# A change to a kernel

A Trainium2 kernel in raw Bass. Each change is traced through the code before it is run; then its result is given, and at the end why.

## The inputs

The reference program's inputs, by name, type and shape:

~~~text
L0_attn_x: float32 [2, 512, 512]
L0_attn_in_proj_w: float32 [18560, 512]
L0_attn_conv_w: float32 [10240, 1, 4]
L0_attn_conv_b: float32 [10240]
L0_attn_dt_bias: float32 [128]
L0_attn_A_log: float32 [128]
L0_attn_D: float32 [128]
L0_attn_norm_w: float32 [8192]
L0_attn_out_proj_w: float32 [512, 8192]
L0_ffn_W: float32 [512, 512]
L0_ffn_b: float32 [512]
L0_ffn_A: float32 [16, 16, 512]
L0_ffn_B: float32 [16, 512, 16]
L0_ffn_probs: float32 [16]
~~~

## The kernel

This version passes the check below. Parts that the changes do not touch are left out, as marked.

~~~python
from contextlib import ExitStack
import numpy as np
import concourse.bass as bass
from concourse import mybir
F32 = mybir.dt.float32
F32R = mybir.dt.float32r
ALU = mybir.AluOpType
ACT = mybir.ActivationFunctionType
BATCH, SEQ, HID = 2, 512, 512
HEADS, HEAD_DIM, STATE, GROUPS, TAPS = 128, 64, 128, 8, 4
INTER = HEADS * HEAD_DIM
P = 128
CHUNKS = SEQ // P
KT = HID // P
UNITS = INTER // GROUPS // P
PAIR = P // HEAD_DIM
GH = HEADS // GROUPS
TILES = 2 + 2 * UNITS
B_TILE, C_TILE = 4, 5
X_TILE = [2 * q if q < 2 else 2 * q + 2 for q in range(UNITS)]
CONVS = 2 + UNITS
CONV_OF = {t: m for m, t in enumerate(sorted([B_TILE, C_TILE] + X_TILE))}
STEPS = BATCH * GROUPS
NORM_EPS = 1e-5
DT_MAX = 100.0
MASKED = -1e30
RAW, SPLIT, OUT_RAW = 6, 3, 4
def reached(eng, semaphore, value):
# ... lines 29 to 74 stand in the diff
        sb = lambda name, shape, dt=F32: ctx.enter_context(nc.sbuf_tensor(name, shape, dt))
        sem = lambda name: ctx.enter_context(nc.semaphore(name))
        xt = sb("xt", [P, TB, HID])
        xn = sb("xn", [P, 2, HID])
# ... lines 79 to 85 stand in the diff
        big = lambda name: sb(name, [P, TB, P])
        z, small, one_plus, logged, dt, sum_a, sum_b, grown, decay = (
            big(n) for n in ("z", "small", "one_plus", "logged", "dt", "sum_a", "sum_b", "grown", "decay"))
        chunk_decay = sb("chunk_decay", [P, BATCH, CHUNKS])
# ... lines 90 to 96 stand in the diff
        dve, act = sem("dve"), sem("act")
        std_ready, xn_ready, turned, high_ready, low_ready = (
            sem(n) for n in ("std_ready", "xn_ready", "turned", "high_ready", "low_ready"))
        wdt_ready, dt_product, abs_ready, exp_ready, one_ready, log_ready = (
            sem(n) for n in ("wdt_ready", "dt_product", "abs_ready", "exp_ready", "one_ready", "log_ready"))
        a_ready, sums_ready, grown_ready, dt_ready = (
            sem(n) for n in ("a_ready", "sums_ready", "grown_ready", "dt_ready"))
        table_turned, table_ready, lora_ready, lora_product = (
            sem(n) for n in ("table_turned", "table_ready", "lora_ready", "lora_product"))
        stats_ready = sem("stats_ready")
        block = ctx.enter_context(nc.Block())
        @block.sync
        def _(sp):
            for b in range(BATCH):
                tb = slice(b * CHUNKS, (b + 1) * CHUNKS)
                sp.dma_start(xt[:, tb], x_tokens[:, tb]).then_inc(x_in[b], 16)
            sp.dma_start(dtb[:], dt_bias).then_inc(small_in, 16)
            sp.dma_start(alog[:], a_log).then_inc(small_in, 16)
            sp.dma_start(wdt[:].rearrange("p k f -> p (k f)"), w_dt).then_inc(small_in, 16)
            sp.dma_start(la[:], lora_a.rearrange("(k p) d -> p k d", p=P)).then_inc(dense_in, 16)
            sp.dma_start(lb[:], lora_b.rearrange("(k p) d -> p k d", p=P)).then_inc(dense_in, 16)
# ... lines 118 to 127 stand in the diff
              .then_inc(stored, 16)
            sp.wait_ge(grown_ready, 1)
            sp.dma_start(by_head(grown_dram), grown[:].rearrange("p (b c) l -> p b (c l)", b=BATCH))\
              .then_inc(stored, 16)
            sp.wait_ge(grown_ready, 2)
            sp.dma_start(chunk_dram.rearrange("(b g) (h c) -> (g h) b c", b=BATCH, c=CHUNKS), chunk_decay[:])\
              .then_inc(stored, 16)
            for kind in range(3):
                sp.wait_ge(table_ready, 2 * (kind + 1))
                for b in range(BATCH):
                    halves = table_dram[b * 2 * GROUPS:(b + 1) * 2 * GROUPS]
# ... lines 139 to 145 stand in the diff
            pool.memset(ident[:], 0.0).then_inc(ident_ready, 1)
            pool.memset(mean_col[:], 1.0 / (INTER // GROUPS)).then_inc(ident_ready, 1)
            pool.memset(eps_col[:], NORM_EPS).then_inc(ident_ready, 1)
            pool.wait_ge(ident_ready, 1)
            pool.affine_select(out=ident[:], in_=ident[:], compare_op=ALU.not_equal, fill=1.0, base=0,
                               pattern=[[-1, P]], channel_multiplier=1).then_inc(ident_ready, 1)
        @block.tensor
        def _(pe):
            pe.wait_ge(ident_ready, 4)
            for tb in range(TB):
                pe.wait_ge(xn_ready, tb + 1)
                if tb >= 4:
                    pe.wait_ge(low_ready, tb - 3)
                for k in range(KT):
# ... lines 160 to 166 stand in the diff
                    pe.matmul(bank[4 + b][:], wdt_high[:, k], low[:, k], start=False, stop=False)
                    mm = pe.matmul(bank[4 + b][:], wdt_low[:, k], high[:, k], start=False, stop=(k == KT - 1))
                mm.then_inc(dt_product, 1)
            pe.wait_ge(lora_ready, ER)
            for k in range(KT):
                for r in range(ER):
                    mm = pe.matmul(bank[k][:], la[:, r, k * P:(k + 1) * P], lb[:, r], start=(r == 0), stop=(r == ER - 1))
                mm.then_inc(lora_product, 1)
            pe.wait_ge(abs_ready, 1)
            for kind, (src, ready, count) in enumerate(((dt, dt_ready, 1), (sum_b, sums_ready, 1),
                                                       (decay, grown_ready, 3))):
                pe.wait_ge(ready, count)
                for b in range(BATCH):
                    to = bank[(4 + 2 * kind + b) % 8]
                    if kind == 2:
                        pe.wait_ge(lora_ready, ER + KT)
                    for c in range(CHUNKS):
                        mm = pe.transpose(to[:, c * P:(c + 1) * P], src[:, b * CHUNKS + c], ident[:])
                    mm.then_inc(table_turned, 1)
        @block.scalar
        def _(s):
            s.wait_ge(small_in, 48)
            s.activation(wdt_high[:], wdt[:], ACT.Copy).then_inc(wdt_ready, 1)
            s.wait_ge(ident_ready, 4)
            for b in range(BATCH):
                s.wait_ge(stats_ready, b + 1)
# ... lines 193 to 199 stand in the diff
            s.activation(a_neg[:], alog[:], ACT.Exp).then_inc(a_ready, 1)
            s.wait_ge(one_ready, 1)
            s.activation(small[:], z[:], ACT.Abs).then_inc(abs_ready, 1)
            s.wait_ge(abs_ready, 1)
            s.activation(small[:], small[:], ACT.Exp, scale=-1.0).then_inc(exp_ready, 1)
            s.wait_ge(one_ready, 2)
            s.activation(logged[:], one_plus[:], ACT.Ln).then_inc(log_ready, 1)
            s.wait_ge(sums_ready, 1)
            s.activation(grown[:], sum_b[:], ACT.Exp).then_inc(grown_ready, 1)
            s.wait_ge(grown_ready, 1)
            s.activation(chunk_decay[:].rearrange("p b c -> p (b c)"), grown[:, :, P - 1], ACT.Copy)\
             .then_inc(grown_ready, 1)
            for i in range(TB):
                last = s.activation(decay[:, i], sum_b[:, i], ACT.Exp, bias=sum_b[:, i, P - 1:P], scale=-1.0)
            last.then_inc(grown_ready, 1)
        @block.vector
        def _(v):
            done = [0]
            def link(op):
                done[0] += 1
                op.then_inc(dve, 1)
                v.wait_ge(dve, done[0])
            for b in range(BATCH):
                v.wait_ge(x_in[b], 16)
                for tb in range(b * CHUNKS, (b + 1) * CHUNKS):
                    link(v.bn_stats(stats[:, tb], xt[:, tb]))
                    last = v.bn_aggr(moments[:, tb], stats[:, tb])
                    if tb % CHUNKS < CHUNKS - 1:
                        link(last)
                last.then_inc(stats_ready, 1)
            v.wait_ge(stats_ready, 2)
            v.wait_ge(std_ready, 2)
            link(v.reciprocal(rstd[:], std[:]))
            v.wait_ge(small_in, 48)
# ... lines 234 to 240 stand in the diff
                                high[:, :, at].bitcast(F32), ALU.subtract).then_inc(low_ready, 1)
            for tb in range(TB):
                if tb >= 2:
                    v.wait_ge(turned, tb - 1)
                v.tensor_scalar(xn[:, tb % 2], xt[:, tb], moments[:, tb, 0:1], rstd[:, tb:tb + 1],
                                ALU.subtract, ALU.mult).then_inc(xn_ready, 1)
# ... lines 247 to 282 left out
            for k in range(KT):
                v.wait_ge(lora_product, k + 1)
                v.tensor_tensor(dense[:, k], bank[k][:], wd[:, k], ALU.add).then_inc(lora_ready, 1)
            for i in range(3 * BATCH):
                kind, b = i // BATCH, i % BATCH
# ... lines 288 to 295 stand in the diff
    state_bank = bank[6]
    carry_bank = bank[7]
    out_banks = (diag_bank[0], diag_bank[1], carry_bank, state_bank)
    LATER = CHUNKS - 1
    H_SLOTS = 4
    with ExitStack() as ctx:
        sb = lambda name, shape, dt=F32: ctx.enter_context(nc.sbuf_tensor(name, shape, dt))
        sem = lambda name: ctx.enter_context(nc.semaphore(name))
        raw = sb("raw", [P, RAW, KT, P])
        w_high, w_low = sb("w_high", [P, SPLIT, KT, P], F32R), sb("w_low", [P, SPLIT, KT, P], F32R)
# ... lines 306 to 308 left out
        sums = sb("sums", [P, 2, PAIR, CHUNKS, P])
        scores = sb("scores", [P, 2, PAIR, CHUNKS, P])
        grown = sb("grown_rows", [P, 2, LATER, P])
        gate = sb("gate", [P, H_SLOTS, SEQ])
        hs = sb("hs", [P, H_SLOTS, SEQ])
# ... lines 314 to 318 left out
        bc_conv = sb("bc_conv", [P, 2, SEQ])
# ... lines 320 to 326 left out
        raw_in = [sem(f"raw_in{i}") for i in range(RAW)]
        out_raw_in = [sem(f"out_raw_in{i}") for i in range(OUT_RAW)]
        sums_in = [sem(f"sums_in{i}") for i in range(2)]
# ... lines 330 to 336 stand in the diff
         diag_done, states_added, state_link, state_ready, carried, skip_added, carry_scaled, y_sum, y_ready,
         y_high_ready, y_low_ready, squared, out_high_ready, out_low_ready) = (
            sem(n) for n in ("gate_ready", "hs_ready", "turned", "xdt_ready", "xdecay_ready", "diff_ready",
                             "masked", "exp_ready", "scores_ready", "diag_done", "states_added", "state_link",
                             "state_ready", "carried", "skip_added", "carry_scaled", "y_sum", "y_ready",
                             "y_high_ready", "y_low_ready", "squared", "out_high_ready", "out_low_ready"))
        square_added = sem("square_added")
        bc_silu, b_turned, b_tok_ready, bc_product, bc_ready, var_done, std_ready, rstd_ready = (
# ... lines 345 to 350 stand in the diff
            if u is None:
                return []
            x = X_TILE[u[2]]
            return [(u[0], u[1], t) for t in ([B_TILE, C_TILE] if bc and u[2] == 2 else []) + [x, x + 1]]
# ... lines 355 to 358 left out
        HALF = UNITS // 2
# ... lines 360 to 363 left out
        def _(sp):
# ... lines 365 to 380 left out
            def body(this, nxt):
                for j in range(UNITS):
# ... lines 383 to 397 left out
                    if u := unit(this, nxt, j + 1):
                        step, g, q = u
                        reached(sp, y_sum, step * UNITS + q - 1)
                        rows = grown_dram[step * UNITS + q].rearrange("(r n) -> r n", r=PAIR)
                        for r in range(PAIR):
                            sp.dma_start(grown[r * HEAD_DIM:(r + 1) * HEAD_DIM, q % 2].rearrange("p c l -> p (c l)"),
                                         rows[r, P:].partition_broadcast(HEAD_DIM)).then_inc(grown_in[q % 2], 16)
                    if u := unit(this, nxt, j + 3):
                        step, g, q = u
                        reached(sp, out_low_ready, step * UNITS + q + 1 - OUT_RAW)
# ... lines 408 to 436 stand in the diff
                reached(pe, w_low_ready, n + 1)
                last, before = (step, t - 3) if t >= 3 else (step - 1, t - 3 + TILES)
                if before in CONV_OF:
# ... lines 440 to 457 stand in the diff
                        pe.wait_ge(xdecay_ready, u + 1)
                        reached(pe, state_ready, u)
                        if j == 0:
                            pe.wait_ge(b_tok_ready, step + 1)
                            reached(pe, mixed_ready, CHUNKS * step)
                        for c in range(LATER):
                            mm = pe.matmul(state_bank[:, c * P:(c + 1) * P], b_tok[:, c],
                                           xdecay[:, s, c].rearrange("p r d -> p (r d)"), start=True, stop=True)
                        mm.then_inc(states_added, 1)
# ... lines 467 to 469 left out
                        for c in range(CHUNKS):
                            for r in range(PAIR):
                                mm = pe.matmul(diag_bank[s][r * HEAD_DIM:(r + 1) * HEAD_DIM, c * P:(c + 1) * P],
# ... lines 473 to 479 stand in the diff
                        reached(pe, xdt_ready, u)
                        if ahead[2] == 1:
                            pe.wait_ge(bc_ready, ahead[0] + 1)
                        for c in range(CHUNKS):
                            mm = pe.transpose(turn_bank[:, c * P:(c + 1) * P], hs[:, s, c * P:(c + 1) * P], ident[:])
                        mm.then_inc(turned, 1)
                    if now:
# ... lines 487 to 490 left out
                        for c in range(LATER):
                            mm = pe.matmul(carry_bank[:, c * P:(c + 1) * P], state[:, c].rearrange("p r d -> p (r d)"),
                                           c_feat[:, (c + 1) * P:(c + 2) * P], start=True, stop=True)
                        mm.then_inc(carried, 1)
                def out_product(c):
                    step = this[0]
                    for q in range(UNITS):
# ... lines 498 to 500 left out
                        at = slice(c * P, (c + 1) * P)
                        pe.matmul(out_banks[c][:], y_high[:, q, at], out_high[:, q], start=(q == 0), stop=False)
                        pe.matmul(out_banks[c][:], y_high[:, q, at], out_low[:, q], start=False, stop=False)
                        mm = pe.matmul(out_banks[c][:], y_low[:, q, at], out_high[:, q], start=False,
# ... lines 505 to 512 stand in the diff
                    pe.wait_ge(square_added, (this[0] + 1) * (UNITS - 1))
                    for c in range(CHUNKS):
                        mm = pe.matmul(state_bank[:, 2 * c:2 * c + 2], square_sum[:, c * P:(c + 1) * P], mean_col[:],
                                       start=True, stop=True)
                    mm.then_inc(var_done, 1)
                if nxt is not None:
                    pe.wait_ge(bc_silu, 2 * nxt[0] + 2)
                    pe.wait_ge(xdt_ready, nxt[0] * UNITS + 1)
                    for c in range(LATER):
                        mm = pe.transpose(turn_bank[:, c * P:(c + 1) * P], b_feat[:, c * P:(c + 1) * P], ident[:])
# ... lines 523 to 526 left out
                if nxt is not None:
                    pe.wait_ge(b_tok_ready, nxt[0] + 1)
                    for c in range(CHUNKS):
                        at = slice(c * P, (c + 1) * P)
                        mm = pe.matmul(turn_bank[:, at], b_feat[:, at], c_feat[:, at], start=True, stop=True)
                    mm.then_inc(bc_product, 1)
                if this is not None:
                    pe.wait_ge(carry_scaled, (this[0] + 1) * UNITS)
                    out_product(2)
# ... lines 536 to 541 stand in the diff
                s.wait_ge(projected, step * TILES + t + 1)
                s.activation(dst, in_bank[t % 3][:], ACT.Identity, scale=tap[:, TAPS - 1:TAPS],
                             bias=tap[:, TAPS:TAPS + 1]).then_inc(tap0_ready, 1)
            def high_part(step, t):
                n = step * TILES + t
                s.wait_ge(raw_in[t % RAW], 16 * (step * (TILES // RAW) + t // RAW + 1))
                reached(s, projected, n + 1 - SPLIT)
                s.activation(w_high[:, t % SPLIT], raw[:, t % RAW], ACT.Copy).then_inc(w_high_ready, 1)
            def finish(step, q):
                u = step * UNITS + q
                s.wait_ge(y_ready, u + 1)
                reached(s, out_done, CHUNKS * step)
                s.activation(y_high[:, q], y[:, q % 2], ACT.Copy, scale=norm_col[:, q:q + 1]).then_inc(y_high_ready, 1)
                if q == 0:
                    reached(s, var_done, step)
                    s.activation(square_sum[:], y[:, 0], ACT.Square).then_inc(squared, 1)
                else:
                    reached(s, square_added, step * (UNITS - 1) + q - 1)
                    s.activation(squares[:], y[:, q % 2], ACT.Square).then_inc(squared, 1)
            def body(this, nxt):
# ... lines 562 to 610 left out
                if this is not None:
                    s.wait_ge(var_done, this[0] + 1)
                    s.activation(g_std[:], state_bank[:, 0:2 * CHUNKS:2], ACT.Sqrt, bias=eps_col[:])\
                     .then_inc(std_ready, 1)
                if nxt is not None:
# ... lines 616 to 621 stand in the diff
                n = step * CONVS + CONV_OF[t]
                if i == 1:
# ... lines 624 to 626 left out
                v.scalar_tensor_tensor(out=dst[:, i:], in0=in_bank[t % 3][:, 0:SEQ - i],
# ... lines 628 to 648 left out
            def carried_state(c, step, q):
# ... lines 650 to 657 left out
                for r in range(PAIR):
                    at = c * P + r * HEAD_DIM
                    op = v.scalar_tensor_tensor(
# ... lines 661 to 666 stand in the diff
                    if ahead:
                        step, g, q = ahead
# ... lines 669 to 671 left out
                        reached(v, diag_done, step * UNITS + q - 1)
# ... lines 673 to 721 left out
                if nxt is not None:
                    for i in range(1, TAPS):
                        tap(i, nxt[0], C_TILE, bc_conv[:, 1], tap_bc[:, 1])
                if this is not None:
                    v.wait_ge(std_ready, this[0] + 1)
                    reached(v, mixed_ready, this[0] * CHUNKS)
                    v.reciprocal(g_rstd[:], g_std[:]).then_inc(rstd_ready, 1)
                    v.wait_ge(rstd_ready, this[0] + 1)
# ... lines 730 to 743 stand in the diff
                n = step * TILES + t
                pool.wait_ge(w_high_ready, n + 1)
                pool.tensor_tensor(w_low[:, t % SPLIT], raw[:, t % RAW], w_high[:, t % SPLIT].bitcast(F32),
                                   ALU.subtract).then_inc(w_low_ready, 1)
# ... lines 748 to 756 left out
            def body(this, nxt):
                for j in range(UNITS):
                    now, ahead = unit(this, nxt, j), unit(this, nxt, j + 1)
                    splits = splits_of(this, nxt, j)
                    if ahead:
                        pool.wait_ge(diff_ready, ahead[0] * UNITS + ahead[2] + 1)
                    for step, g, t in splits[:1]:
                        low_part(step, t)
                    if ahead:
                        at = scores[:, ahead[2] % 2].rearrange("p r c l -> p (r c) l")
                        pool.affine_select(out=at, in_=at, compare_op=ALU.is_ge, fill=MASKED, base=0,
                                           pattern=[[0, PAIR * CHUNKS], [1, P]], channel_multiplier=-1)\
                            .then_inc(masked, 1)
                    if now and j > 0:
                        gated(now[0], j - 1)
                    for step, g, t in splits[1:]:
                        low_part(step, t)
                    if now:
                        pool.wait_ge(out_high_ready, now[0] * UNITS + j + 1)
                        pool.tensor_tensor(out_low[:, j], out_raw[:, j % OUT_RAW], out_high[:, j].bitcast(F32),
                                           ALU.subtract).then_inc(out_low_ready, 1)
                    if now and j > 1:
                        add_squares(now[0], j - 1)
                    if ahead:
                        step, g, q = ahead
                        pool.wait_ge(xdt_ready, step * UNITS + q + 1)
                        reached(pool, states_added, step * UNITS + q - 1)
                        col = table_of(DECAY, q)[:, :, 0:LATER].rearrange("p r c -> p c r")
                        pool.tensor_tensor(xdecay[:, q % 2], xdt[:, q % 2, 0:LATER],
                                           col.unsqueeze(3).to_broadcast([P, LATER, PAIR, HEAD_DIM]), ALU.mult)\
                            .then_inc(xdecay_ready, 1)
                if this is not None:
                    gated(this[0], UNITS - 1)
                if nxt is not None:
                    step, g, t = last_split(nxt)
                    low_part(step, t)
# ... lines 793 to 886 stand in the diff
    a = {k.removeprefix("L0_"): np.asarray(v) for k, v in inputs.items()}
    c = np.ascontiguousarray
    def tiles(w):
        return w.reshape(-1, P, KT, P).transpose(0, 3, 2, 1).reshape(-1, P, KT * P)
    w = tiles(a["attn_in_proj_w"])
    gates, xs, rest = w[:GROUPS * UNITS], w[GROUPS * UNITS:2 * GROUPS * UNITS], w[2 * GROUPS * UNITS:]
    units = np.stack([xs, gates], 1).reshape(GROUPS, 2 * UNITS, P, KT * P)
    w_in = np.concatenate([units[:, :B_TILE], rest[:GROUPS, None], rest[GROUPS:2 * GROUPS, None], units[:, B_TILE:]], 1)
# ... lines 895 to 898 left out
    unit_cols = cols.reshape(2 * GROUPS, UNITS // 2, P, -1).transpose(0, 2, 1, 3).reshape(2 * GROUPS, P, -1)
    conv_bc = np.stack([taps[nx:nx + GROUPS], taps[nx + GROUPS:]], 2).reshape(GROUPS, P, -1)
# ... lines 901 to 917 left out
~~~

## The check

Each version is built for the chip and then run in the instruction-level simulator with its race detector on. The run must end, and the outputs must be finite and agree with the reference within bounds. A version can fail by a data race, a semaphore race, a deadlock, NaN or inf, wrong values, a read of memory that it has not written, or a refusal by the build. The simulator fills memory that was never written with NaN and refuses most reads of bytes that still belong to an earlier tile.

## Change 1, to the kernel above

~~~diff
--- before.py
+++ after.py
@@ -29,46 +29,42 @@
     if not isinstance(value, int) or value > 0:
         eng.wait_ge(semaphore, value)
 def over_groups(eng, body):
-    body(None, (0, 0))
-    body((0, 0), (1, 1))
+    body(None, (0, 0, 0))
+    body((0, 0, 0), (1, 1, 0))
     with eng.Fori(1, GROUPS - 1) as i:
-        body((i, i), (i + 1, i + 1))
-    body((GROUPS - 1, GROUPS - 1), (GROUPS, 0))
+        body((i, i, 0), (i + 1, i + 1, 0))
+    body((GROUPS - 1, GROUPS - 1, 0), (GROUPS, 0, 1))
     with eng.Fori(GROUPS, STEPS - 1) as i:
-        body((i, i - GROUPS), (i + 1, i - (GROUPS - 1)))
-    body((STEPS - 1, GROUPS - 1), None)
+        body((i, i - GROUPS, 1), (i + 1, i - (GROUPS - 1), 1))
+    body((STEPS - 1, GROUPS - 1, 1), None)
 def unit(this, nxt, j):
     at = this if j < UNITS else nxt
     return None if at is None else (at[0], at[1], j % UNITS)
 def build(nc, x, w_in, w_dt, conv_bc, unit_cols, dt_bias, a_log, w_out, w_dense, lora_a, lora_b, probs,
           bias, out):
     scratch = lambda name, shape: nc.dram_tensor(name, shape, F32, kind="Internal").ap()
-    x_high_dram, x_low_dram = scratch("x_high_dram", [P, KT * SEQ]), scratch("x_low_dram", [P, KT * SEQ])
     sums_dram = scratch("sums_dram", [STEPS * UNITS, PAIR * SEQ])
     grown_dram = scratch("grown_dram", [STEPS * UNITS, PAIR * SEQ])
     table_dram = scratch("table_dram", [2 * STEPS, P, 3 * GH // 2 * CHUNKS])
     chunk_dram = scratch("chunk_dram", [STEPS, GH * CHUNKS])
-    mixed_dram = scratch("mixed_dram", [BATCH, P, CHUNKS * HID])
+    mixed_dram = scratch("mixed_dram", [P, CHUNKS * HID])
+    dense_dram = scratch("dense_dram", [P, KT * HID])
     x_tokens = x.rearrange("b (c p) d -> p (b c) d", p=P)
     out_tokens = out.rearrange("b (c p) d -> p (b c) d", p=P)
     with ExitStack() as ctx:
         sb = lambda name, shape, dt=F32: ctx.enter_context(nc.sbuf_tensor(name, shape, dt))
         bank = [ctx.enter_context(nc.psum_tensor(f"bank{i}", [P, 512], F32)) for i in range(8)]
-        x_high, x_low = sb("x_high", [P, KT, SEQ], F32R), sb("x_low", [P, KT, SEQ], F32R)
+        x_high, x_low = sb("x_high", [P, BATCH, KT, SEQ], F32R), sb("x_low", [P, BATCH, KT, SEQ], F32R)
         mixed = sb("mixed", [P, CHUNKS, HID])
-        dense = sb("dense", [P, KT, HID])
         ident = sb("ident", [P, P])
         mean_col = sb("mean_col", [P, 2])
         eps_col = sb("eps_col", [P, 1])
-        prologue(nc, bank, x_high, x_low, mixed, dense, ident, mean_col, eps_col, x_tokens, w_dt, dt_bias, a_log,
-                 w_dense, lora_a, lora_b, probs, x_high_dram, x_low_dram, sums_dram, grown_dram, table_dram,
-                 chunk_dram)
-        mixer(nc, bank, x_high, x_low, mixed, ident, mean_col, eps_col, x_tokens, w_in, conv_bc, unit_cols,
-              w_out, x_high_dram, x_low_dram, sums_dram, grown_dram, table_dram, chunk_dram, mixed_dram)
-        adapter(nc, bank, mixed, dense, ident, eps_col, bias, mixed_dram, out_tokens)
-def prologue(nc, bank, x_high, x_low, mixed, dense, ident, mean_col, eps_col, x_tokens, w_dt, dt_bias, a_log,
-             w_dense, lora_a, lora_b, probs, x_high_dram, x_low_dram, sums_dram, grown_dram, table_dram,
-             chunk_dram):
+        prologue(nc, bank, x_high, x_low, mixed, ident, mean_col, eps_col, x_tokens, w_dt, dt_bias, a_log, w_dense,
+                 lora_a, lora_b, probs, dense_dram, sums_dram, grown_dram, table_dram, chunk_dram)
+        mixer(nc, bank, x_high, x_low, mixed, ident, mean_col, eps_col, x_tokens, w_in, conv_bc, unit_cols, w_out,
+              bias, dense_dram, sums_dram, grown_dram, table_dram, chunk_dram, mixed_dram, out_tokens)
+def prologue(nc, bank, x_high, x_low, mixed, ident, mean_col, eps_col, x_tokens, w_dt, dt_bias, a_log, w_dense,
+             lora_a, lora_b, probs, dense_dram, sums_dram, grown_dram, table_dram, chunk_dram):
     TB = BATCH * CHUNKS
     ER = lora_a.shape[0] // P
     with ExitStack() as ctx:
@@ -79,7 +75,6 @@
         stats = sb("stats", [P, TB, 6])
         moments = sb("moments", [P, TB, 2])
         std, rstd = sb("std", [P, TB]), sb("rstd", [P, TB])
-        next_high, next_low = sb("next_high", [P, KT, SEQ], F32R), sb("next_low", [P, KT, SEQ], F32R)
         wdt = sb("wdt", [P, KT, P])
         wdt_high, wdt_low = sb("wdt_high", [P, KT, P], F32R), sb("wdt_low", [P, KT, P], F32R)
         dtb, alog, a_neg = sb("dtb", [P, 1]), sb("alog", [P, 1]), sb("a_neg", [P, 1])
@@ -90,7 +85,7 @@
         table = sb("table", [P, 3, BATCH, HEADS, CHUNKS])
         la, lb = sb("la", [P, ER, HID]), sb("lb", [P, ER, HID])
         pr = sb("pr", [P, ER])
-        wd = sb("wd", [P, KT, HID])
+        wd, dense = sb("wd", [P, KT, HID]), sb("dense", [P, KT, HID])
         x_in = [sem(f"x_in{b}") for b in range(BATCH)]
         small_in, dense_in, mixed_in, stored = sem("small_in"), sem("dense_in"), sem("mixed_in"), sem("stored")
         ident_ready = sem("ident_ready")
@@ -118,10 +113,6 @@
             sp.dma_start(pr[:], probs).then_inc(dense_in, 16)
             sp.dma_start(wd[:], w_dense.rearrange("(k p) d -> p k d", p=P)).then_inc(dense_in, 16)
             sp.dma_start(mixed[:], x_tokens[:, 0:CHUNKS]).then_inc(mixed_in, 16)
-            sp.wait_ge(high_ready, TB)
-            sp.dma_start(x_high_dram, next_high[:].rearrange("p k s -> p (k s)").bitcast(F32)).then_inc(stored, 16)
-            sp.wait_ge(low_ready, TB)
-            sp.dma_start(x_low_dram, next_low[:].rearrange("p k s -> p (k s)").bitcast(F32)).then_inc(stored, 16)
             sp.wait_ge(sums_ready, 1)
             by_head = lambda t: t.rearrange("(b q) (r n) -> (q r) b n", b=BATCH, r=PAIR)
             sp.dma_start(by_head(sums_dram), sum_b[:].rearrange("p (b c) l -> p b (c l)", b=BATCH))\
@@ -139,7 +130,9 @@
                     sp.dma_start(halves.rearrange("g p (k n) -> k p g n", k=3)[kind],
                                  table[:, kind, b].rearrange("p (g h) c -> p g (h c)", g=2 * GROUPS))\
                       .then_inc(stored, 16)
-            sp.wait_ge(stored, 16 * (5 + 3 * BATCH))
+            sp.wait_ge(lora_ready, ER + KT)
+            sp.dma_start(dense_dram, dense[:].rearrange("p k d -> p (k d)")).then_inc(stored, 16)
+            sp.wait_ge(stored, 16 * (4 + 3 * BATCH))
             sp.wait_ge(mixed_in, 16)
         @block.gpsimd
         def _(pool):
@@ -160,7 +153,7 @@
                     mm = pe.transpose(bank[tb % 4][:, k * P:(k + 1) * P], xn[:, tb % 2, k * P:(k + 1) * P], ident[:])
                 mm.then_inc(turned, 1)
             pe.wait_ge(wdt_ready, 2)
-            for b, (high, low) in enumerate(((x_high, x_low), (next_high, next_low))):
+            for b, (high, low) in enumerate((x_high[:, b], x_low[:, b]) for b in range(BATCH)):
                 pe.wait_ge(low_ready, CHUNKS * (b + 1))
                 for k in range(KT):
                     pe.matmul(bank[4 + b][:], wdt_high[:, k], high[:, k], start=(k == 0), stop=False)
@@ -193,7 +186,7 @@
                 tb = slice(b * CHUNKS, (b + 1) * CHUNKS)
                 s.activation(std[:, tb], moments[:, tb, 1], ACT.Sqrt, bias=eps_col[:]).then_inc(std_ready, 1)
             for tb in range(TB):
-                high = x_high if tb < CHUNKS else next_high
+                high = x_high[:, tb // CHUNKS]
                 s.wait_ge(turned, tb + 1)
                 s.activation(high[:, :, tb % CHUNKS * P:(tb % CHUNKS + 1) * P],
                              bank[tb % 4][:].rearrange("p (k t) -> p k t", k=KT), ACT.Copy).then_inc(high_ready, 1)
@@ -234,7 +227,7 @@
             v.wait_ge(wdt_ready, 1)
             v.tensor_tensor(wdt_low[:], wdt[:], wdt_high[:].bitcast(F32), ALU.subtract).then_inc(wdt_ready, 1)
             def split_low(tb):
-                low, high = (x_low, x_high) if tb < CHUNKS else (next_low, next_high)
+                low, high = x_low[:, tb // CHUNKS], x_high[:, tb // CHUNKS]
                 at = slice(tb % CHUNKS * P, (tb % CHUNKS + 1) * P)
                 v.wait_ge(high_ready, tb + 1)
                 v.tensor_tensor(low[:, :, at], bank[tb % 4][:].rearrange("p (k t) -> p k t", k=KT),
@@ -288,8 +281,8 @@
                 v.wait_ge(table_turned, i + 1)
                 v.tensor_copy(table[:, kind, b].rearrange("p h c -> p c h"),
                               bank[(4 + i) % 8][:].rearrange("p (c h) -> p c h", c=CHUNKS)).then_inc(table_ready, 1)
-def mixer(nc, bank, x_high, x_low, mixed, ident, mean_col, eps_col, x_tokens, w_in, conv_bc, unit_cols,
-          w_out, x_high_dram, x_low_dram, sums_dram, grown_dram, table_dram, chunk_dram, mixed_dram):
+def mixer(nc, bank, x_high, x_low, mixed, ident, mean_col, eps_col, x_tokens, w_in, conv_bc, unit_cols, w_out,
+          bias, dense_dram, sums_dram, grown_dram, table_dram, chunk_dram, mixed_dram, out_tokens):
     in_bank = bank[0:3]
     turn_bank = bank[3]
     diag_bank = bank[4:6]
@@ -330,7 +323,7 @@
         grown_in = [sem(f"grown_in{i}") for i in range(2)]
         tables_in, chunk_in, cols_in = ([sem(f"{n}{i}") for i in range(2)] for n in ("tables_in", "chunk_in", "cols_in"))
         tap_bc_in = sem("tap_bc_in")
-        x_reload, mixed_store, mixed_load = sem("x_reload"), sem("mixed_store"), sem("mixed_load")
+        mixed_store, mixed_load = sem("mixed_store"), sem("mixed_load")
         w_high_ready, w_low_ready, projected = sem("w_high_ready"), sem("w_low_ready"), sem("projected")
         tap0_ready, tap_chain, conv_ready = sem("tap0_ready"), sem("tap_chain"), sem("conv_ready")
         (gate_ready, hs_ready, turned, xdt_ready, xdecay_ready, diff_ready, masked, exp_ready, scores_ready,
@@ -345,6 +338,18 @@
             sem(n) for n in ("bc_silu", "b_turned", "b_tok_ready", "bc_product", "bc_ready", "var_done",
                              "std_ready", "rstd_ready"))
         out_done, mixed_ready = sem("out_done"), sem("mixed_ready")
+        TB = BATCH * CHUNKS
+        first_mixed = scores[:].rearrange("p q r c l -> p (q r) (c l)")
+        dense = sums[:].rearrange("p q r c l -> p (q r) (c l)")
+        xa = [first_mixed[:, c] for c in range(CHUNKS)] + [mixed[:, c] for c in range(CHUNKS)]
+        xn, xt = hs[:, 0:2], hs[:, 2:4]
+        bias_row = bc_conv[:, 0]
+        stats, moments = sb("stats2", [P, TB, 6]), sb("moments2", [P, TB, 2])
+        std, rstd = sb("std2", [P, TB]), sb("rstd2", [P, TB])
+        dense_in, bias_in, mean_ready, ln_std_ready, ln_rstd_ready, xn_ready, xt_turned, xt_ready, product, biased, ready, stored = (
+            sem(n) for n in ("dense_in", "bias_in", "mean_ready", "ln_std_ready", "ln_rstd_ready", "xn_ready2",
+                             "xt_turned", "xt_ready", "product", "biased", "result_ready", "stored2"))
+        stats_link = sem("stats_link")
         block = ctx.enter_context(nc.Block())
         def tiles_of(this, nxt, j, bc=True):
             u = unit(this, nxt, j)
@@ -408,29 +413,31 @@
                         sp.dma_start(out_raw[:, q % OUT_RAW], w_out[g * UNITS + q]).then_inc(out_raw_in[q % OUT_RAW], 16)
                     if nxt is None:
                         continue
-                    step, g = nxt
+                    step, g, _ = nxt
                     if j == 3:
                         reached(sp, conv_ready, (step - 1) * CONVS + CONV_OF[C_TILE] + 1)
                         sp.dma_start(tap_bc[:].rearrange("p t k -> p (t k)"), conv_bc[g]).then_inc(tap_bc_in, 16)
-                    if j == 5:
-                        if isinstance(step, int) and step == GROUPS:
-                            sp.wait_ge(projected, step * TILES)
-                            sp.dma_start(x_high[:].bitcast(F32).rearrange("p k s -> p (k s)"), x_high_dram)\
-                              .then_inc(x_reload, 16)
-                            sp.dma_start(x_low[:].bitcast(F32).rearrange("p k s -> p (k s)"), x_low_dram)\
-                              .then_inc(x_reload, 16)
-                if this is not None and isinstance(this[0], int) and (this[0] + 1) % GROUPS == 0:
-                    b = this[0] // GROUPS
-                    sp.wait_ge(mixed_ready, CHUNKS * (this[0] + 1))
-                    sp.dma_start(mixed_dram[b], mixed[:].rearrange("p c d -> p (c d)")).then_inc(mixed_store, 16)
-                    sp.wait_ge(mixed_store, 16 * (b + 1))
-                    if b + 1 < BATCH:
-                        sp.dma_start(mixed[:], x_tokens[:, (b + 1) * CHUNKS:(b + 2) * CHUNKS])\
-                          .then_inc(mixed_load, 16)
+                if nxt is not None and isinstance(nxt[0], int) and nxt[0] == GROUPS:
+                    sp.wait_ge(mixed_ready, CHUNKS * GROUPS)
+                    sp.dma_start(mixed_dram, mixed[:].rearrange("p c d -> p (c d)")).then_inc(mixed_store, 16)
+                    sp.wait_ge(mixed_store, 16)
+                    sp.dma_start(mixed[:], x_tokens[:, CHUNKS:]).then_inc(mixed_load, 16)
+                if nxt is None:
+                    sp.wait_ge(bc_silu, 2 * STEPS)
+                    sp.dma_start(bias_row, bias.partition_broadcast(P)).then_inc(bias_in, 16)
+                    sp.wait_ge(diff_ready, STEPS * UNITS)
+                    sp.dma_start(dense.rearrange("p k d -> p (k d)"), dense_dram).then_inc(dense_in, 16)
+                    sp.wait_ge(diag_done, STEPS * UNITS)
+                    sp.dma_start(first_mixed.rearrange("p c d -> p (c d)"), mixed_dram).then_inc(mixed_load, 16)
             over_groups(sp, body)
+            for tb in range(TB):
+                sp.wait_ge(ready, tb + 1)
+                sp.dma_start(out_tokens[:, tb], xa[tb]).then_inc(stored, 16)
+            sp.wait_ge(stored, 16 * TB)
         @block.tensor
         def _(pe):
-            def project(step, t):
+            def project(at, t):
+                step, _, b = at
                 n, slot = step * TILES + t, t % SPLIT
                 to = in_bank[t % 3]
                 reached(pe, w_high_ready, n + 1)
@@ -440,18 +447,16 @@
                     reached(pe, conv_ready, last * CONVS + CONV_OF[before] + 1)
                 else:
                     reached(pe, gate_ready, last * UNITS + X_TILE.index(before - 1) + 1)
-                if isinstance(step, int) and step == GROUPS and t == 0:
-                    pe.wait_ge(x_reload, 32)
                 for k in range(KT):
-                    pe.matmul(to[:], w_high[:, slot, k], x_high[:, k], start=(k == 0), stop=False)
-                    pe.matmul(to[:], w_high[:, slot, k], x_low[:, k], start=False, stop=False)
-                    mm = pe.matmul(to[:], w_low[:, slot, k], x_high[:, k], start=False, stop=(k == KT - 1))
+                    pe.matmul(to[:], w_high[:, slot, k], x_high[:, b, k], start=(k == 0), stop=False)
+                    pe.matmul(to[:], w_high[:, slot, k], x_low[:, b, k], start=False, stop=False)
+                    mm = pe.matmul(to[:], w_low[:, slot, k], x_high[:, b, k], start=False, stop=(k == KT - 1))
                 mm.then_inc(projected, 1)
             def body(this, nxt):
                 for j in range(UNITS):
                     now, ahead, second = (unit(this, nxt, j + i) for i in range(3))
                     if second:
-                        project(second[0], X_TILE[second[2]])
+                        project(this if j + 2 < UNITS else nxt, X_TILE[second[2]])
                     if now:
                         step, g, _ = now
                         u, s = step * UNITS + j, j % 2
@@ -473,7 +478,7 @@
                                                xdt[:, s, c, r], scores[:, s, r, c], start=True, stop=True)
                         mm.then_inc(diag_done, 1)
                     if second:
-                        project(second[0], X_TILE[second[2]] + 1)
+                        project(this if j + 2 < UNITS else nxt, X_TILE[second[2]] + 1)
                     if ahead:
                         u, s = ahead[0] * UNITS + ahead[2], ahead[2] % H_SLOTS
                         pe.wait_ge(hs_ready, u + 1)
@@ -505,8 +510,8 @@
                                        stop=(q == UNITS - 1))
                     mm.then_inc(out_done, 1)
                 if nxt is not None:
-                    project(nxt[0], B_TILE)
-                    project(nxt[0], C_TILE)
+                    project(nxt, B_TILE)
+                    project(nxt, C_TILE)
                 if this is not None:
                     pe.wait_ge(skip_added, (this[0] + 1) * UNITS - 1)
                     out_product(0)
@@ -536,6 +541,26 @@
                     pe.wait_ge(std_ready, this[0] + 1)
                     out_product(3)
             over_groups(pe, body)
+            def product_of(tb):
+                pe.wait_ge(xt_ready, tb + 1)
+                if tb == 0:
+                    pe.wait_ge(dense_in, 16)
+                if tb >= 2:
+                    pe.wait_ge(ready, tb - 1)
+                for k in range(KT):
+                    mm = pe.matmul(bank[2 + tb % 2][:], xt[:, tb % 2, k * P:(k + 1) * P], dense[:, k],
+                                   start=(k == 0), stop=(k == KT - 1))
+                mm.then_inc(product, 1)
+            for tb in range(TB):
+                pe.wait_ge(xn_ready, tb + 1)
+                if tb >= 2:
+                    pe.wait_ge(xt_ready, tb - 1)
+                for k in range(KT):
+                    mm = pe.transpose(bank[tb % 2][:, k * P:(k + 1) * P], xn[:, tb % 2, k * P:(k + 1) * P], ident[:])
+                mm.then_inc(xt_turned, 1)
+                if tb >= 1:
+                    product_of(tb - 1)
+            product_of(TB - 1)
         @block.scalar
         def _(s):
             def tap0(step, t, dst, tap):
@@ -616,6 +641,15 @@
                     s.wait_ge(bc_product, nxt[0] + 1)
                     s.activation(bc[:].rearrange("p c l -> p (c l)"), turn_bank[:], ACT.Copy).then_inc(bc_ready, 1)
             over_groups(s, body)
+            for b in range(BATCH):
+                s.wait_ge(mean_ready, b + 1)
+                tb = slice(b * CHUNKS, (b + 1) * CHUNKS)
+                s.activation(std[:, tb], moments[:, tb, 1], ACT.Sqrt, bias=eps_col[:]).then_inc(ln_std_ready, 1)
+                for tb in range(b * CHUNKS, (b + 1) * CHUNKS):
+                    s.wait_ge(xt_turned, tb + 1)
+                    if tb >= 2:
+                        s.wait_ge(product, tb - 1)
+                    s.activation(xt[:, tb % 2], bank[tb % 2][:], ACT.Copy).then_inc(xt_ready, 1)
         @block.vector
         def _(v):
             def tap(i, step, t, dst, tap):
@@ -661,6 +695,35 @@
                         out=state[:, c, r], in0=state[:, c - 1, r], scalar=chunk_tab[:, PAIR * q + r, c:c + 1],
                         in1=state_bank[:, at:at + HEAD_DIM], op0=ALU.mult, op1=ALU.add)
                 op.then_inc(state_link if c < LATER - 1 else state_ready, 1)
+            def norm_stats(b):
+                if b == 0:
+                    v.wait_ge(mixed_load, 32)
+                else:
+                    v.wait_ge(mixed_ready, STEPS * CHUNKS)
+                at = range(b * CHUNKS, (b + 1) * CHUNKS)
+                for tb in at:
+                    op = v.bn_stats(stats[:, tb], xa[tb])
+                op.then_inc(stats_link, 1)
+                v.wait_ge(stats_link, b + 1)
+                for tb in at:
+                    op = v.bn_aggr(moments[:, tb], stats[:, tb])
+                op.then_inc(mean_ready, 1)
+            def norm_stats_end(b):
+                at = slice(b * CHUNKS, (b + 1) * CHUNKS)
+                v.wait_ge(ln_std_ready, b + 1)
+                v.reciprocal(rstd[:, at], std[:, at]).then_inc(ln_rstd_ready, 1)
+            def normed(tb):
+                b = tb // CHUNKS
+                v.wait_ge(mean_ready, b + 1)
+                v.wait_ge(ln_rstd_ready, b + 1)
+                if tb >= 2:
+                    v.wait_ge(xt_turned, tb - 1)
+                v.tensor_scalar(xn[:, tb % 2], xa[tb], moments[:, tb, 0:1], rstd[:, tb:tb + 1],
+                                ALU.subtract, ALU.mult).then_inc(xn_ready, 1)
+            def finish(tb):
+                v.wait_ge(product, tb + 1)
+                v.wait_ge(biased, tb + 1)
+                v.tensor_tensor(xa[tb], bank[2 + tb % 2][:], xa[tb], ALU.add).then_inc(ready, 1)
             def body(this, nxt):
                 for j in range(UNITS):
                     now, ahead, second = (unit(this, nxt, j + i) for i in range(3))
@@ -730,14 +793,28 @@
                     if isinstance(this[0], int) and this[0] == GROUPS:
                         v.wait_ge(mixed_load, 16)
                     add_out(0)
+                    if nxt is None:
+                        norm_stats(0)
                     add_out(1)
                 if nxt is not None:
                     v.wait_ge(bc_ready, nxt[0] + 1)
                     score(nxt[0], 0)
                 if this is not None:
                     add_out(2)
+                    if nxt is None:
+                        norm_stats_end(0)
+                        normed(0)
+                        normed(1)
                     add_out(3)
             over_groups(v, body)
+            norm_stats(1)
+            norm_stats_end(1)
+            for tb in range(TB):
+                if tb >= 1:
+                    finish(tb - 1)
+                if tb + 1 < TB and tb >= 1:
+                    normed(tb + 1)
+            finish(TB - 1)
         @block.gpsimd
         def _(pool):
             def low_part(step, t):
@@ -793,94 +870,10 @@
                 if this is not None:
                     add_squares(this[0], UNITS - 1)
             over_groups(pool, body)
-def adapter(nc, bank, mixed, dense, ident, eps_col, bias, mixed_dram, out_tokens):
-    TB = BATCH * CHUNKS
-    with ExitStack() as ctx:
-        sb = lambda name, shape, dt=F32: ctx.enter_context(nc.sbuf_tensor(name, shape, dt))
-        sem = lambda name: ctx.enter_context(nc.semaphore(name))
-        xa = sb("xa", [P, TB, HID])
-        xn = sb("xn2", [P, 2, HID])
-        xt = sb("xt2", [P, 2, HID])
-        bias_row = sb("bias_row", [P, HID])
-        stats, moments = sb("stats2", [P, TB, 6]), sb("moments2", [P, TB, 2])
-        std, rstd = sb("std2", [P, TB]), sb("rstd2", [P, TB])
-        loaded = [sem(f"loaded{b}") for b in range(BATCH)]
-        bias_in, stats_ready, std_ready, xn_ready, turned, xt_ready, product, ready, link_sem, stored = (
-            sem(n) for n in ("bias_in", "stats2_ready", "std2_ready", "xn2_ready", "turned2", "xt2_ready",
-                             "product", "result_ready", "link2", "stored2"))
-        block = ctx.enter_context(nc.Block())
-        @block.sync
-        def _(sp):
-            for b in range(BATCH):
-                sp.dma_start(xa[:, b * CHUNKS:(b + 1) * CHUNKS].rearrange("p c d -> p (c d)"), mixed_dram[b])\
-                  .then_inc(loaded[b], 16)
-            sp.dma_start(bias_row[:], bias.partition_broadcast(P)).then_inc(bias_in, 16)
+            pool.wait_ge(bias_in, 16)
             for tb in range(TB):
-                sp.wait_ge(ready, tb + 1)
-                sp.dma_start(out_tokens[:, tb], xa[:, tb]).then_inc(stored, 16)
-            sp.wait_ge(stored, 16 * TB)
-        @block.tensor
-        def _(pe):
-            def product_of(tb):
-                pe.wait_ge(xt_ready, tb + 1)
-                if tb >= 2:
-                    pe.wait_ge(ready, tb - 1)
-                for k in range(KT):
-                    mm = pe.matmul(bank[2 + tb % 2][:], xt[:, tb % 2, k * P:(k + 1) * P], dense[:, k],
-                                   start=(k == 0), stop=(k == KT - 1))
-                mm.then_inc(product, 1)
-            for tb in range(TB):
-                pe.wait_ge(xn_ready, tb + 1)
-                if tb >= 2:
-                    pe.wait_ge(xt_ready, tb - 1)
-                for k in range(KT):
-                    mm = pe.transpose(bank[tb % 2][:, k * P:(k + 1) * P], xn[:, tb % 2, k * P:(k + 1) * P], ident[:])
-                mm.then_inc(turned, 1)
-                if tb >= 1:
-                    product_of(tb - 1)
-            product_of(TB - 1)
-        @block.scalar
-        def _(s):
-            for b in range(BATCH):
-                s.wait_ge(stats_ready, b + 1)
-                tb = slice(b * CHUNKS, (b + 1) * CHUNKS)
-                s.activation(std[:, tb], moments[:, tb, 1], ACT.Sqrt, bias=eps_col[:]).then_inc(std_ready, 1)
-            for tb in range(TB):
-                s.wait_ge(turned, tb + 1)
-                if tb >= 2:
-                    s.wait_ge(product, tb - 1)
-                s.activation(xt[:, tb % 2], bank[tb % 2][:], ACT.Copy).then_inc(xt_ready, 1)
-        @block.vector
-        def _(v):
-            done = [0]
-            def link(op):
-                done[0] += 1
-                op.then_inc(link_sem, 1)
-                v.wait_ge(link_sem, done[0])
-            def finish(tb):
-                v.wait_ge(product, tb + 1)
-                v.tensor_tensor(xa[:, tb], bank[2 + tb % 2][:], xa[:, tb], ALU.add).then_inc(ready, 1)
-            for b in range(BATCH):
-                v.wait_ge(loaded[b], 16)
-                for tb in range(b * CHUNKS, (b + 1) * CHUNKS):
-                    link(v.bn_stats(stats[:, tb], xa[:, tb]))
-                    last = v.bn_aggr(moments[:, tb], stats[:, tb])
-                    if tb % CHUNKS < CHUNKS - 1:
-                        link(last)
-                last.then_inc(stats_ready, 1)
-            v.wait_ge(stats_ready, 2)
-            v.wait_ge(std_ready, 2)
-            link(v.reciprocal(rstd[:], std[:]))
-            v.wait_ge(bias_in, 16)
-            for tb in range(TB):
-                if tb >= 2:
-                    v.wait_ge(turned, tb - 1)
-                v.tensor_scalar(xn[:, tb % 2], xa[:, tb], moments[:, tb, 0:1], rstd[:, tb:tb + 1],
-                                ALU.subtract, ALU.mult).then_inc(xn_ready, 1)
-                link(v.tensor_tensor(xa[:, tb], xa[:, tb], bias_row[:], ALU.add))
-                if tb >= 1:
-                    finish(tb - 1)
-            finish(TB - 1)
+                pool.wait_ge(xn_ready, tb + 1)
+                pool.tensor_tensor(xa[tb], xa[tb], bias_row, ALU.add).then_inc(biased, 1)
 def kernel(**inputs):
     from concourse import bacc
     from concourse.bass_utils import run_bass_kernel_spmd
~~~

### Trace

1. The hunks in order.
- `over_groups`: bodies now receive triples (step, group, batch).
- `build`: `x_high`/`x_low` hold both batches; the x scratch is gone, `dense_dram` is new, and `mixed_dram` holds one batch.
- Prologue: `next_high`/`next_low` removed, `dense` local and stored to DRAM, `stored` count 4 + 3*BATCH.
- Mixer setup: `first_mixed` over `scores`, `dense` over `sums`, `xn`/`xt` over `hs`, `bias_row` over `bc_conv[:, 0]`, and new statistics tiles and semaphores.
- sync: x reload removed; one mixed store and load at step 8; bias, dense and first_mixed loads in the last body; output stores.
- tensor: `project(at, t)` picks the batch; adapter loops use banks 0 to 3.
- scalar: a tail of Sqrt and copies, nested by batch.
- vector: `norm_stats`, `norm_stats_end`, `normed`, `finish`, partly inside the last body.
- gpsimd: bias addition moved here. The separate `adapter` block is deleted.

2. Batch index. `body((GROUPS - 1, GROUPS - 1, 0), (GROUPS, 0, 1))` projects units of `this` with b = 0 and units of `nxt` with b = 1. In `project(this if j + 2 < UNITS else nxt, ...)`, j = 5 gives unit 7 of `this`, and j = 6 gives unit 0 of `nxt`. That agrees with `unit`. Both x halves are written in the prologue, so the removed `x_reload` wait has no write left to guard.

3. Prologue store. Does `sp.wait_ge(lora_ready, ER + KT)` ever pass? The tensor queue already waits on ER + KT before its kind-2 transposes, and the printed vector loop adds KT after the first ER. Stores counted in `stored`: sums, grown, chunk, dense and six tables, ten in all, and 16*(4+6) is 160. The count closes.

4. Aliased sizes. `sums` and `scores` are each 2*2*4*128 = 2048 floats per partition, viewed as [128, 4, 512], which is KT*HID or CHUNKS*HID. `hs` is [128, 4, 512], so `xn` takes slots 0 and 1 and `xt` slots 2 and 3. `bc_conv[:, 0]` is 512 wide, which equals HID. The shapes fit.

5. Could the last-body loads overwrite live data? Bias waits `bc_silu` at 32, which is both SiLUs of all 16 steps. Dense waits `diff_ready` at 128, the count that follows the last score difference. `first_mixed` waits `diag_done` at 128, the last matmul that reads `scores`. These waits match the printed consumers; part of `score` is left out. No later unit exists when `nxt is None`.

6. `mixed_load`. The first load gives 16 at the passage to step 8 and the second gives 32 in the last body. `v.wait_ge(mixed_load, 32)` needs both full sets, so a partial count of one cannot stand for the other. The Trainium skill's DMA page says only the full increment means all data landed, and 32 is full for two DMAs. The old guard `this[0] == GROUPS` lies on a loop register, not an int, so it does not fire. That line and the place of the load are unchanged, and it is not a fault that the diff introduces. The body of `add_out` is left out.

7. Does `norm_stats(0)` inside the last body block itself? The vector queue has issued its unit loop and `add_out(0)` by then. The sync queue needs `bc_silu`, `diff_ready` and `diag_done`, all produced in the unit loops or earlier, so the load arrives. bn_stats runs on tb 0 to 3, `stats_link` reaches 1, bn_aggr follows, and `mean_ready` becomes 1.

8. First batch on scalar. After `over_groups`, `s.wait_ge(mean_ready, 1)` passes and the Sqrt on `std[:, 0:4]` gives `ln_std_ready` = 1. The vector's `norm_stats_end(0)` waits for 1 and sets `ln_rstd_ready` = 1. The scalar's last body ends at `g_std`, which depends on `var_done`, not on `add_out(1)`, so this handshake completes.

9. `normed(0)` and `normed(1)` follow in the body and write `hs` slots 0 and 1, units 4 and 5 of the last step. The tensor queue waits `skip_added` at (16*8) - 1 = 127 before `out_product(0)`, so both units are past their skip. `xn_ready` is 2, then `add_out(3)` completes the body.

10. Tensor queue after the body. tb = 0: `xn_ready` 1 passes, transposes into bank 0, `xt_turned` 1. tb = 1: `xn_ready` 2 passes, `xt_turned` 2, then `product_of(0)` after `xt_ready` 1 and `dense_in` 16. tb = 2: `pe.wait_ge(xn_ready, 3)` needs `normed(2)`.

11. Where is `normed(2)` issued? After `over_groups` the vector program is `norm_stats(1)`, `norm_stats_end(1)`, then the loop. At tb = 0 it issues nothing (both branches need tb >= 1). At tb = 1 it issues `finish(0)` and then `normed(2)`. Thus `normed(2)` stands behind `v.wait_ge(ln_std_ready, 2)` in `norm_stats_end(1)`.

12. Who gives the second `ln_std_ready`? Only the scalar's Sqrt for b = 1. Is that Sqrt reachable early? The copies are indented inside the batch loop: `for tb in range(b * CHUNKS, (b + 1) * CHUNKS):` stands under `for b in range(BATCH):`. With b = 0 the scalar queue must copy tb 0, 1, 2 and 3 before `s.wait_ge(mean_ready, 2)` and the second Sqrt.

13. Those copies by hand. tb = 0: `xt_turned` 1 passes. tb = 1: `xt_turned` 2 passes. tb = 2: `s.wait_ge(xt_turned, 3)` needs the tensor transposes of tb = 2, which wait `xn_ready` 3, which only `normed(2)` gives. That instruction waits in the vector queue behind `ln_std_ready` 2, which the scalar gives only after tb = 3. The cycle is scalar → tensor → vector → scalar. No other increment of `xn_ready`, `xt_turned` or `ln_std_ready` is printed in the mixer.

14. Could schedule or timing break the cycle? Each wait belongs to one engine's program order and the counts are fixed, so the state is `xn_ready` 2, `xt_turned` 2, `ln_std_ready` 1 on every schedule. The old adapter avoided it: both Sqrts came in their own loop before any copy, and both statistics came before any `normed`.

15. Remaining places. gpsimd waits `xn_ready` tb + 1 before adding bias to `xa[tb]`, after the reader of the raw value; it touches SBUF only, and `finish` waits `biased`. gpsimd also stops at `xn_ready` 3. The sync queue stops at `ready` 1, since `finish(0)` stands behind the vector's blocked wait. Banks 0 to 3 are reused only after the output products, whose inputs depend on all earlier readers of those banks.

16. SBUF space: the mixer gains 16 KiB per partition of x for the second batch and sheds 8 KiB of `dense`, plus about 320 bytes of statistics. The total cannot be formed with the tile lines left out, so a refusal for space is a small residue.

17. Weighing: no race or wrong operand was found before the tail, and the three-engine cycle of step 13 is certain on every schedule once the tail is reached. The forecast is a hang: scalar at `xt_turned` 3, tensor at `xn_ready` 3, vector at `ln_std_ready` 2.

Verdict before the run: it deadlocks (chance of passing: 2 in 100).

### Result

The version deadlocked.

~~~text
DeadlockException: Deadlock detected!
simulate(): machine quiescent with 12 timeline(s) still parked — deadlock:
  Core 0: DVE waits for ACT, ACT waits for PE, PE waits for DVE.
  The program has branches, so an instruction said to be still to come may never run.
  Core 0: DVE is stuck at I-8392 (Reciprocal, kernel.py:714): ln_std_ready (Sem195) is 1 and must be >= 2. ACT I-6402 (Activation, kernel.py:647) would add 1, but comes 4 instructions after I-6396, where ACT is stuck.
  Core 0: ACT is stuck at I-6396 (EventSemaphore, just before kernel.py:652): xt_turned (Sem198) is 2 and must be >= 3. PE I-4975 (Matmult, kernel.py:559) would add 1, but comes 4 instructions after I-4971, where PE is stuck; 5 more instructions would add to it.
  Core 0: PE is stuck at I-4971 (EventSemaphore, just before kernel.py:559): xn_ready2 (Sem197) is 2 and must be >= 3. DVE I-8399 (Tensor
~~~

## Trying a fix

Step 13 found this cycle. DVE's `Reciprocal` wants `ln_std_ready` 2 and sees 1; ACT stands at `xt_turned` 2 of 3; PE at `xn_ready2` 2 of 3. The message is cut at DVE's I-8399. Moving the copies behind both Sqrts frees the second Sqrt.

~~~diff
--- before.py
+++ after.py
@@ -646,9 +646,9 @@
                 tb = slice(b * CHUNKS, (b + 1) * CHUNKS)
                 s.activation(std[:, tb], moments[:, tb, 1], ACT.Sqrt, bias=eps_col[:]).then_inc(ln_std_ready, 1)
-                for tb in range(b * CHUNKS, (b + 1) * CHUNKS):
-                    s.wait_ge(xt_turned, tb + 1)
-                    if tb >= 2:
-                        s.wait_ge(product, tb - 1)
-                    s.activation(xt[:, tb % 2], bank[tb % 2][:], ACT.Copy).then_inc(xt_ready, 1)
+            for tb in range(TB):
+                s.wait_ge(xt_turned, tb + 1)
+                if tb >= 2:
+                    s.wait_ge(product, tb - 1)
+                s.activation(xt[:, tb % 2], bank[tb % 2][:], ACT.Copy).then_inc(xt_ready, 1)
         @block.vector
         def _(v):
~~~

`mean_ready` 2 needs `add_out(3)` and `norm_stats(1)`, neither of which needs a copy into `xt`. The second Sqrt therefore runs, and `finish(0)` precedes `normed(2)` with `product` and `biased` at 1. Counts and SBUF space are unchanged. The tail never ran past `normed(1)`, so a race over `hs`, `mixed` or the aliased tiles may still be hidden; that is the main doubt. Chance of passing: 83 in 100.

The patched version passed the check.

The pass confirms the cycle and shows no hidden race in the tail under the check; the patched version was not run on a chip. The patch cures the fault. It gives up an overlap: the copies of tb 0 and 1, and `product_of(0)`, now stand behind the second Sqrt and so behind `add_out(3)` and `norm_stats(1)`. By the printed waits, a second Sqrt placed between the copies of tb 1 and 2 would keep it. That `add_out(3)` needs no copy into `xt` rests on left-out lines, and the pass agrees with it. "The tail never ran past `normed(1)`" is false: DVE stood in `norm_stats_end(1)`, after `norm_stats(1)`.

## Why change 1 failed

The rule comes from the code and the message: one engine's instructions wait in program order, so a cycle closes when each of several queues waits for an instruction that stands behind the next queue's own wait. In the first kernel both Sqrts ran in a loop before any copy, and that protected these lines.

A chip would hang too: the Trainium skill's page on debugging hangs names an unsatisfiable set of semaphore waits as a usual cause.

The trace in hindsight. The forecast of a deadlock was right. Step 13 decided it, and steps 10 to 12 supplied the other edges. The counts in step 14 and the targets in step 17 are those in the message.

Steps 5, 6 and 15 lean on left-out lines, of `score`, `add_out` and the bank readers. The space doubt of step 16 was settled by the failing run, since the build finished and the simulator ran to the cycle. The doubts about aliased buffers were open beyond that point; the patched version ran through the tail, and the check found no race or wrong value there.

To carry over. When a per-batch statistic and a per-tile loop are merged across several engine queues, run the first batch by hand and check that the second batch's producer does not sit behind tiles whose own supply waits for that second batch.
